# A change to a kernel

A Trainium2 kernel in raw Bass for eight cores. Each change is traced through the code before it is run; then its result is given, and at the end why.

## The inputs

From the reference program:

~~~python
kernel_name = 'mk_recurrent_d1_jaxref_4096_84cf19'
def setup_inputs(seed: int = 0):
    np.random.seed(seed)
    _w = jnp.asarray
    def _L0_attn_setup():
        import math
        import jax, jax.numpy as jnp
        import numpy as np
        NUM_HEADS = 32
        HIDDEN = 4096
        HEAD_DIM = HIDDEN // NUM_HEADS
        NEG_INF = -1e+30
        def _alibi_slopes(n: int) -> jnp.ndarray:
            cp2 = 2 ** math.floor(math.log2(n))
            base = 2.0 ** (-2.0 ** (-(math.log2(cp2) - 3)))
            slopes = base ** np.arange(1, cp2 + 1, dtype=np.float64)
            if cp2 != n:
                extra_base = 2.0 ** (-2.0 ** (-(math.log2(2 * cp2) - 3)))
                rem = min(cp2, n - cp2)
                extra = extra_base ** np.arange(1, 1 + 2 * rem, 2, dtype=np.float64)
                slopes = np.concatenate([slopes, extra])
            return jnp.asarray(slopes, dtype=jnp.float32)
        key = jax.random.key(seed)
        k1, k2, k3 = jax.random.split(key, 3)
        B, S = (2, 2048)
        hidden_states = jax.random.normal(k1, (B, S, HIDDEN), dtype=jnp.float32)
        Wqkv = jax.random.normal(k2, (HIDDEN, NUM_HEADS * HEAD_DIM + 2 * HEAD_DIM), dtype=jnp.float32) * 0.02
        Wo = jax.random.normal(k3, (HIDDEN, HIDDEN), dtype=jnp.float32) * 0.02
        return {'hidden_states': hidden_states, 'Wqkv': Wqkv, 'Wo': Wo}
    _L0_attn_in = _L0_attn_setup()
    def _L0_ffn_setup():
        import jax, jax.numpy as jnp
        import numpy as np
        HIDDEN = 4096
        INTER = 11008
        SPARSITY = 0.5
        def _ternary_weight(key, out_dim, in_dim, sparsity):
            k_mask, k_sign = jax.random.split(key)
            nonzero = jax.random.bernoulli(k_mask, 1.0 - sparsity, (out_dim, in_dim))
            sign = jnp.where(jax.random.bernoulli(k_sign, 0.5, (out_dim, in_dim)), 1.0, -1.0)
            return (nonzero * sign).astype(jnp.float32)
        key = jax.random.key(seed)
        kx, kg, ku, kd, ksg, ksu, ksd = jax.random.split(key, 7)
        x = jax.random.normal(kx, (4, 2048, HIDDEN), dtype=jnp.float32)
        Wg = _ternary_weight(kg, INTER, HIDDEN, SPARSITY)
        Wu = _ternary_weight(ku, INTER, HIDDEN, SPARSITY)
        Wd = _ternary_weight(kd, HIDDEN, INTER, SPARSITY)
        ag = jax.random.uniform(ksg, (INTER,), dtype=jnp.float32, minval=0.5, maxval=1.5) / np.sqrt(HIDDEN)
        au = jax.random.uniform(ksu, (INTER,), dtype=jnp.float32, minval=0.5, maxval=1.5) / np.sqrt(HIDDEN)
        ad = jax.random.uniform(ksd, (HIDDEN,), dtype=jnp.float32, minval=0.5, maxval=1.5) / np.sqrt(INTER)
        return {'x': x, 'Wg': Wg, 'Wu': Wu, 'Wd': Wd, 'ag': ag, 'au': au, 'ad': ad}
    _L0_ffn_in = _L0_ffn_setup()
    _d = {
        "L0_attn_hidden_states": _L0_attn_in["hidden_states"],
        "L0_attn_Wqkv": _L0_attn_in["Wqkv"],
        "L0_attn_Wo": _L0_attn_in["Wo"],
        "L0_ffn_Wg": _L0_ffn_in["Wg"],
        "L0_ffn_Wu": _L0_ffn_in["Wu"],
        "L0_ffn_Wd": _L0_ffn_in["Wd"],
        "L0_ffn_ag": _L0_ffn_in["ag"],
        "L0_ffn_au": _L0_ffn_in["au"],
        "L0_ffn_ad": _L0_ffn_in["ad"],
    }
    _x0 = _d["L0_attn_hidden_states"]
    _d["L0_attn_hidden_states"] = jax.random.normal(jax.random.fold_in(jax.random.key(seed), 1), (2, 4096, 4096), dtype=_x0.dtype)
    del _x0
    return _d
~~~

## The kernel

This version passes the check below. Parts that the changes do not touch are left out, as marked.

~~~python
import math
from contextlib import ExitStack
import numpy as np
import concourse.bass as bass
import concourse.mybir as mybir
from concourse.bass_utils import run_bass_kernel_spmd
F32 = mybir.dt.float32
BF16 = mybir.dt.bfloat16
AF = mybir.ActivationFunctionType
ALU = mybir.AluOpType
AX = mybir.AxisListType
B, S, HID, NH, DH, INTER = 2, 4096, 4096, 32, 128, 11008
HC = HID // 128
IC = INTER // 128
NBLK = S // 128
OWN = 32
TQ = NBLK * OWN
OTH = 128 - OWN
SCALE = 1.0 / math.sqrt(DH)
EPS = 1e-5
# ... lines 21 to 27 stand in the diff
LNM = 14
def _alibi_slopes(n=NH):
    cp2 = 2 ** math.floor(math.log2(n))
    base = 2.0 ** (-(2.0 ** (-(math.log2(cp2) - 3))))
    slopes = base ** np.arange(1, cp2 + 1, dtype=np.float64)
    if cp2 != n:
        extra_base = 2.0 ** (-(2.0 ** (-(math.log2(2 * cp2) - 3))))
        rem = min(cp2, n - cp2)
        extra = extra_base ** np.arange(1, 1 + 2 * rem, 2, dtype=np.float64)
# ... lines 37 to 39 left out
NCH = (16, 32)
def width(half, c):
    return 512 - 32 * (c - 16 * half) if c >= 16 * half else 512
UOFF = ([], [])
UTOT = []
for _h in (0, 1):
    _o = 0
    for _c in range(NCH[_h]):
        UOFF[_h].append(_o)
        _o += width(_h, _c)
# ... lines 50 to 55 stand in the diff
    if n % 2 == 1:
        return t
    return t // 2 if t % 2 == 0 else None
M = {}
_c = 16512
def _put(name, nbytes):
    global _c
    M[name] = _c
    _c = (_c + nbytes + 31) // 32 * 32
_put("ones_bf", 256); _put("I_bf", 256); _put("idf", 512)
# ... lines 66 to 71 stand in the diff
M["ktsb"] = 85376
M["vk"] = 93568
M["u0"] = 101760
M["u1"] = 119168
M["acc"] = 169344
M["mb"] = 173440
# ... lines 78 to 86 stand in the diff
M["wkv"] = 150912
M["xcv"] = 167296
assert M["xcv"] + 16384 <= M["at"]
M["atT"] = 101760
M["wo"] = 167296
M["sst"] = 183680
M["hA"] = 19840
M["hB"] = 191872
M["hC"] = 101760
M["wd"] = 159104
M["gE"] = 181632
M["sE"] = 183680
M["xE"] = 187776
assert M["xE"] + 4096 <= 191872 and M["hB"] + 18 * 2048 <= 229344
WDP = ((0, 22), (22, 44), (44, 65), (65, 86))
HLOADS = [("hA", 0, 10), ("hA", 10, 20), ("hA", 20, 30), ("hA", 30, 40),
          ("hB", 40, 49), ("hB", 49, 58),
          ("hC", 58, 67), ("hC", 67, 76), ("hC", 76, 86)]
S_BK = (4, 5)
PV_BK, RS_BK = 6, 7
def main_items():
    ffn = [(kind, ic) for ic in range(IC) for kind in ("g", "u")]
    items, done = ffn[:FIRST] + [("q", 0)], FIRST
# ... lines 110 to 116 stand in the diff
    return items + ffn[done:]
ITEMS = main_items()
NPAIR = 32 * len(ITEMS)
def other_runs(x):
    runs, o = [], 256 * x
    while o < 256 * (x + 1):
        blk, r = o // OTH, o % OTH
        n = min(OTH - r, 256 * (x + 1) - o)
        whole = (256 * (x + 1) - o) // OTH
        if r == 0 and whole > 1:
            runs.append((o - 256 * x, whole * OTH, blk, 0, whole))
            o += whole * OTH
        else:
            runs.append((o - 256 * x, n, blk, r, 1))
            o += n
    return runs
def x_buf(i):
    return i % 3 if i < 8 else i % 2
def x_turn(i):
# ... lines 136 to 141 stand in the diff
    def main(upto):
        nonlocal pos
        if upto > pos:
            ev.append(("m", pos, upto))
            pos = upto
    def release():
        nonlocal released
        if pending:
            ev.append(("gate", pending.pop()))
        while released < pos // 32:
            if ITEMS[released][0] == "u" and pending:
                ev.append(("gate", pending.pop()))
            ev.append(("rel", released))
            if ITEMS[released][0] == "g":
                pending.append(released)
            released += 1
    def turn(i, pairs, last):
        for g in range(8):
            if g == 7 and i + 1 < 32:
                ev.append(("ln", i + 1))
            ev.append(("tr", i, g))
            release()
            main(pos + (pairs if g < 7 else last))
    ev.append(("ln", 0))
    for i in range(8):
        ev.append(("nm", i))
        if i >= 4:
            ev.append(("mh", (i - 4) // 2, 0, 16 * (i % 2), 16 * (i % 2) + 16))
        turn(i, 0, 0)
        if i in (3, 7):
            ev.append(("kv", i // 4))
    ev.append(("mh", 0, 1, 0, 32))
    ev.append(("mh", 1, 1, 0, 32))
    pos = 64
    for i in range(8, 32):
        ev.append(("nm", i))
        turn(i, 1, LNM - 7)
        if i % 2 == 1:
            ev.append(("kv", 2 + (i - 8) // 2))
    for q in range(8):
        ev.append(("vt", q))
# ... lines 183 to 212 stand in the diff
    release()
    return ev
def build_nc():
    nc = bass.Bass("TRN2", target_bir_lowering=False)
    def din(name, shape):
        return nc.dram_tensor(name, shape, F32, kind="ExternalInput").ap()
    x_own = din("x_own", [TQ, HID])
    x_oth = din("x_oth", [S - TQ, HID])
    x_ownT = din("x_ownT", [HC, 128, TQ])
    wq4 = din("wq4", [NH, 128, HC, 128])
# ... lines 223 to 226 left out
    wo4 = din("wo4", [HC, 128, NH, 128])
# ... lines 228 to 231 left out
    maskd = din("maskd", [128, OWN])
# ... lines 233 to 235 left out
    at_d = nc.dram_tensor("at_d", [NH, 128, TQ], BF16, kind="Internal").ap()
    s_d = nc.dram_tensor("s_d", [HC, 128, TQ], F32, kind="Internal").ap()
    def sb(name, shape, dt, at=None, off=0):
        return nc.alloc_sbuf_tensor_at(name, shape, dt, offset=M[at or name] + off).ap()
    ones_bf = sb("ones_bf", [128, 128], BF16)
# ... lines 241 to 247 left out
    mask = sb("mask", [128, OWN], F32)
# ... lines 249 to 253 left out
    mx = sb("mx", [128, 4], F32)
    mhi = sb("mhi", [128, 4], BF16)
    mlo = sb("mlo", [128, 4], BF16)
    xn = sb("xn", [128, HC, TQ], BF16)
    ktsb = sb("ktsb", [128, S], BF16)
    vk = sb("vk", [128, NBLK, 128], BF16)
    ub = [sb("u0", [128, UTOT[0]], F32), sb("u1", [128, UTOT[1]], F32)]
    pb = [sb("p0", [128, 2 * UTOT[0]], BF16, at="u0"),
          sb("p1", [128, 2 * UTOT[1]], BF16, at="u1")]
    acc = sb("acc", [128, 2, 512], F32)
# ... lines 264 to 270 stand in the diff
    xtile = [sb(f"xtile{i}", [128, HID], F32, at="xtile", off=i * 16384) for i in (0, 1)]
    xtile.append(sb("xtile2", [128, HID], F32, at="xcv"))
    xntok = sb("xntok", [128, HID], BF16)
    vT = sb("vT", [128, S], BF16)
    wkv = sb("wkv", [128, 2, HC, 128], BF16)
    xcv = sb("xcv", [128, HC, 256], BF16)
    atT = sb("atT", [128, NH, TQ], BF16)
    wo = sb("wo", [128, 2, HC, 128], BF16)
    sst = sb("sst", [128, 2, TQ], F32)
# ... lines 280 to 287 left out
        reg = "hA" if ic < 40 else "hB" if ic < 58 else "hC"
        t, o = hreg[reg]
        return t[:, ic - o, 512 * half:512 * half + 512]
    ktv = ktsb.rearrange("d (j r) -> d j r", r=128)
    vTv = vT.rearrange("d (j r) -> d j r", r=128)
    P = nc.alloc_psum_tensor("P", [128, 8, 512], F32).ap()
    est = ExitStack()
    SM = {}
    names = ["c0", "c1", "c2", "c3", "c4", "c5", "c6", "c7", "ones",
# ... lines 297 to 303 stand in the diff
             "xl0", "xl1", "out0", "out1"]
    names += [f"hl{j}" for j in range(len(HLOADS))]
# ... lines 306 to 311 stand in the diff
            consts = ((idf, ident), (ag_t, agd), (au_t, aud), (ad_t, addv), (kpos, kposd),
                      (mask, maskd))
            for j, (dst, src) in enumerate(consts):
                q.dma_start(dst[:], src[:, :]).then_inc(SM[f"c{j}"], 16)
            def x_load(i):
                src = (x_own[i * 128:(i + 1) * 128, :] if i < 8
                       else x_oth[(i - 8) * 128:(i - 7) * 128, :])
# ... lines 319 to 331 stand in the diff
                                    ).then_inc(SM["atl"], 16)
            def h_store(ic):
                q.wait_ge(SM["h"], ic + 1)
                q.dma_start(h_d[ic, :, :], hst[:, ic % 2, :]).then_inc(SM[f"hd{ic % 2}"], 16)
            x_load(0)
            x_load(1)
            x_load(2)
            for ev in sched:
# ... lines 340 to 347 stand in the diff
            q.wait_ge(SM["hd1"], 16 * 43)
            q.wait_ge(SM["fm"], len(ITEMS))
            for j, (reg, lo, hi) in enumerate(HLOADS[:6]):
                t, o = hreg[reg]
                q.dma_start(t[:, lo - o:hi - o, :],
                            h_d[lo:hi, :, :].rearrange("c p t -> p c t")
                            ).then_inc(SM[f"hl{j}"], 16)
            for oc in range(HC):
                q.wait_ge(SM["oa"], oc + 1)
                q.wait_ge(SM["ob"], oc + 1)
                q.dma_start(s_d[oc, :, :], sst[:, oc % 2, :]).then_inc(SM[f"sd{oc % 2}"], 16)
            for j, (reg, lo, hi) in enumerate(HLOADS):
# ... lines 360 to 383 left out
        def _(g):
# ... lines 385 to 388 left out
            for k, (kind, idx) in enumerate(ITEMS):
                if k == 0:
                    g.wait_ge(SM["x0"], 32)
                elif k == 2:
                    g.wait_ge(SM["x0"], 48)
                elif k >= RING:
# ... lines 395 to 397 left out
            g.wait_ge(SM["at"], NU)
# ... lines 399 to 402 left out
                            ).then_inc(SM[f"wo{oc % 2}"], 16)
            g.wait_ge(SM["om"], HC)
            for oc in range(HC):
                for pc, (lo, hi) in enumerate(WDP):
                    if oc >= 1:
                        g.wait_ge(SM["dm"], 4 * (oc - 1) + pc + 1)
                    g.dma_start(wd[:, pc, 0:hi - lo, :], wd4[oc, :, lo:hi, :]
                                ).then_inc(SM[f"wd{pc}"], 16)
        @block.tensor
# ... lines 412 to 418 stand in the diff
                if k >= 2:
                    t.wait_ge(SM["trev"], k - 1)
                for c in range(4):
                    cc = 4 * g + c
                    ins = t.matmul(P[:, S_BK[k % 2], c * 128:(c + 1) * 128],
                                   xntok[:, cc * 128:(cc + 1) * 128], I_bf[:],
                                   start=True, stop=True)
                ins.then_inc(SM["trp"], 1)
            def kv(x):
# ... lines 428 to 431 left out
                for f in range(2):
                    for cc in range(HC):
                        if x < 2:
                            out = P[:, (PV_BK, RS_BK)[f], :]
                            rhs = xn[:, cc, 512 * x:512 * x + 512]
                        else:
                            out = P[:, (PV_BK, RS_BK)[f], 0:256]
                            rhs = xcv[:, cc, :]
                        ins = t.matmul(out, wkv[:, f, cc, :], rhs,
                                       start=(cc == 0), stop=(cc == HC - 1))
                    ins.then_inc(SM["kv"], 1)
            def vt(q):
# ... lines 444 to 448 left out
                for c in range(4):
                    j = 4 * q + c
                    ins = t.matmul(P[:, S_BK[q % 2], c * 128:(c + 1) * 128],
                                   vT[:, j * 128:(j + 1) * 128], I_bf[:], start=True, stop=True)
                ins.then_inc(SM["vtp"], 1)
            def main_half(k, half, lo, hi):
# ... lines 455 to 457 left out
                for cc in range(lo, hi):
                    ins = t.matmul(P[:, 2 * k + half, :], wring[:, k, cc, :],
                                   xn[:, cc, 512 * half:512 * half + 512],
                                   start=(cc == 0), stop=(cc == HC - 1))
                if half == 1 and hi == HC:
                    ins.then_inc(SM["fm"], 1)
            def main(lo, hi):
                for p in range(lo, hi):
                    k, cc = p // 32, p % 32
                    st = 2 * (k % 2)
                    if cc == 0:
                        t.wait_ge(SM[f"w{k % RING}"], 16 * (k // RING + 1))
                        if k >= 2:
                            kind, idx = ITEMS[k - 2]
                            t.wait_ge(SM[{"q": "qt", "g": "gg", "u": "h"}[kind]], idx + 1)
                    for half in range(2):
                        ins = t.matmul(P[:, st + half, :], wring[:, k % RING, cc, :],
                                       xn[:, cc, 512 * half:512 * half + 512],
# ... lines 476 to 548 stand in the diff
                elif ev[0] == "kv":
                    kv(ev[1])
                elif ev[0] == "vt":
                    vt(ev[1])
                elif ev[0] == "mh":
# ... lines 554 to 569 stand in the diff
            for oc in range(HC):
                t.wait_ge(SM[f"wo{oc % 2}"], 16 * (oc // 2 + 1))
                if oc >= 4:
                    t.wait_ge(SM["oa"], oc - 3)
                    t.wait_ge(SM["ob"], oc - 3)
                for cc in range(NH):
                    for half in range(2):
                        ins = t.matmul(P[:, (2 * oc + half) % 8, :], wo[:, oc % 2, cc, :],
                                       atT[:, cc, 512 * half:512 * half + 512],
                                       start=(cc == 0), stop=(cc == NH - 1))
                ins.then_inc(SM["om"], 1)
            t.wait_ge(SM["oa"], HC)
            t.wait_ge(SM["ob"], HC)
            first_ic = {lo: j for j, (_, lo, _) in enumerate(HLOADS)}
            for oc in range(HC):
                if oc >= 4:
                    t.wait_ge(SM["gE"], 2 * oc - 6)
                for pc, (lo, hi) in enumerate(WDP):
                    t.wait_ge(SM[f"wd{pc}"], 16 * (oc + 1))
                    for ic in range(lo, hi):
                        if oc == 0 and ic in first_ic:
                            t.wait_ge(SM[f"hl{first_ic[ic]}"], 16)
                        for half in range(2):
                            ins = t.matmul(P[:, 2 * (oc % 4) + half, :], wd[:, pc, ic - lo, :],
                                           hview(ic, half), start=(ic == 0), stop=(ic == IC - 1))
                            if ic == IC - 1 and half == 0:
                                ins.then_inc(SM["ea"], 1)
                    ins.then_inc(SM["dm"], 1)
# ... lines 598 to 603 stand in the diff
            nac = [0]
            def ln(i):
                v.wait_ge(SM[f"x{x_buf(i)}"], 16 * x_turn(i))
                for j in range(8):
                    ins = v.bn_stats(bst[:, i % 2, j * 6:(j + 1) * 6],
                                     xtile[x_buf(i)][:, j * 512:(j + 1) * 512])
                ins.then_inc(SM["bs"], 1)
                v.wait_ge(SM["bs"], i + 1)
                v.bn_aggr(mv[:, i % 2, :], bst[:, i % 2, :]).then_inc(SM["mvs"], 1)
# ... lines 613 to 615 left out
            def nm(i):
# ... lines 617 to 619 left out
                v.tensor_scalar(xntok[:], xtile[x_buf(i)][:], mv[:, i % 2, 0:1],
                                rstd[:, i % 2, 0:1], ALU.subtract, ALU.mult
                                ).then_inc(SM["xn"], 1)
            def head_bias(h):
                v.tensor_scalar(skp[:, h % 2, :], kpos[:], float(SLOPES[h]), None, ALU.mult
                                ).then_inc(SM["skp"], 1)
            def shift(n, c):
                half = n % 2
                N = width(half, c)
                o = UOFF[half][c]
                if c == 0:
                    v.wait_ge(SM["mbe"], n + 1)
# ... lines 632 to 645 stand in the diff
                    if n >= 2:
                        v.wait_ge(SM["tm"], n - 1)
                    ins = v.tensor_copy(acc[:, n % 2, :], ub[half][:, o:o + N])
                else:
                    v.wait_ge(SM["ac"], nac[0])
                    ins = v.tensor_tensor(acc[:, n % 2, 512 - N:512],
                                          acc[:, n % 2, 512 - N:512], ub[half][:, o:o + N],
                                          ALU.max)
                ins.then_inc(SM["ac"], 1)
                nac[0] += 1
# ... lines 656 to 690 stand in the diff
                v.scalar_tensor_tensor(sgs[:, :, :], sgs[:, :, :], 1.0, P[:, st:st + 2, :],
                                       ALU.add, ALU.mult).then_inc(SM["gg"], 1)
            def ffn(k, ic):
                st = 2 * (k % 2)
                v.wait_ge(SM["fm"], k + 1)
                v.wait_ge(SM["gg"], ic + 1)
                if ic >= 2:
                    v.wait_ge(SM[f"hd{ic % 2}"], 16 * (ic // 2))
                v.scalar_tensor_tensor(hst[:, ic % 2, :].rearrange("p (b k) -> p b k", k=512),
                                       P[:, st:st + 2, :], au_t[:, ic:ic + 1],
                                       sgs[:, :, :], ALU.mult, ALU.mult
                                       ).then_inc(SM["h"], 1)
            v.wait_ge(SM["c1"], 16)
            v.wait_ge(SM["c2"], 16)
            v.tensor_scalar(ag_t[:], ag_t[:], 0.5, None, ALU.mult).then_inc(SM["cs"], 1)
            v.wait_ge(SM["cs"], 1)
            v.tensor_tensor(au_t[:], au_t[:], ag_t[:], ALU.mult).then_inc(SM["cs"], 1)
            v.wait_ge(SM["cs"], 2)
            head_bias(0)
            for ev in sched:
                if ev[0] == "ln":
# ... lines 712 to 724 stand in the diff
                    ffn(ev[1], ITEMS[ev[1]][1])
            for oc in range(HC):
                v.wait_ge(SM["om"], oc + 1)
                if oc >= 2:
                    v.wait_ge(SM[f"sd{oc % 2}"], 16 * (oc // 2))
                v.tensor_copy(sst[:, oc % 2, 512:1024], P[:, (2 * oc + 1) % 8, :]
                              ).then_inc(SM["ob"], 1)
            for e in range(2 * HC):
                oc, half = e // 2, e % 2
                v.wait_ge(SM["gE"], e + 1)
                v.wait_ge(SM[f"sl{half}"], 16 * (oc + 1))
                v.tensor_tensor(sE[:, half, :], gE[:], sE[:, half, :], ALU.mult
# ... lines 737 to 739 left out
                v.tensor_tensor(xE[:, half, :], xE[:, half, :], sE[:, half, :], ALU.add
                                ).then_inc(SM["o"], 1)
        @block.scalar
        def _(s):
# ... lines 744 to 753 left out
            def tr(i, g):
# ... lines 755 to 763 left out
                s.activation(dst, P[:, S_BK[k % 2], :].rearrange("p (c t) -> p c t", t=128),
                             AF.Copy).then_inc(SM["trev"], 1)
            def kv(x):
                for f, dst in ((0, ktv), (1, vTv)):
                    s.wait_ge(SM["kv"], 2 * x + f + 1)
                    bk = (PV_BK, RS_BK)[f]
                    if x < 2:
                        d = dst[:, 16 * x:16 * x + 16, 0:OWN]
                        src = P[:, bk, :].rearrange("d (j r) -> d j r", r=OWN)
                        ins = s.activation(d, src, AF.Copy)
                    else:
                        for first, n, blk, r, nb in other_runs(x - 2):
                            d = dst[:, blk:blk + nb, OWN + r:OWN + r + n // nb]
                            src = P[:, bk, first:first + n].rearrange("d (j r) -> d j r", j=nb)
                            ins = s.activation(d, src, AF.Copy)
                    ins.then_inc(SM["kve"], 1)
            def vt(q):
                s.wait_ge(SM["vtp"], q + 1)
                s.activation(vk[:, 4 * q:4 * q + 4, :],
                             P[:, S_BK[q % 2], :].rearrange("p (c d) -> p c d", d=128),
                             AF.Copy).then_inc(SM["vte"], 1)
            def qt_out(k, h):
                s.wait_ge(SM["fm"], k + 1)
                if h >= 2:
                    s.wait_ge(SM["s"], 48 * (h - 1))
                s.activation(qt[:, h % 2, :].rearrange("p (b k) -> p b k", k=512),
                             P[:, 2 * (k % 2):2 * (k % 2) + 2, :], AF.Copy,
# ... lines 791 to 807 stand in the diff
                N = width(half, c)
                o = UOFF[half][c]
# ... lines 810 to 826 stand in the diff
                if ic >= 1:
                    s.wait_ge(SM["h"], ic)
                s.activation(sgs[:, :, :], P[:, st:st + 2, :], AF.Tanh,
                             scale=ag_t[:, ic:ic + 1]).then_inc(SM["sil"], 1)
            for ev in sched:
                if ev[0] == "ln":
                    ln(ev[1])
                elif ev[0] == "tr":
                    tr(ev[1], ev[2])
                elif ev[0] == "kv":
# ... lines 837 to 845 stand in the diff
                elif ev[0] == "rel" and ITEMS[ev[1]][0] == "g":
                    ffn(ev[1], ITEMS[ev[1]][1])
            for oc in range(HC):
                s.wait_ge(SM["om"], oc + 1)
                if oc >= 2:
                    s.wait_ge(SM[f"sd{oc % 2}"], 16 * (oc // 2))
                s.activation(sst[:, oc % 2, 0:512], P[:, (2 * oc) % 8, :], AF.Copy
                             ).then_inc(SM["oa"], 1)
            for e in range(2 * HC):
# ... lines 855 to 864 left out
                s.activation(gE[:], P[:, 2 * (oc % 4) + half, :], AF.Silu,
# ... lines 866 to 868 left out
def _rows(c):
    b, p = c // 4, c % 4
    blk = 128 * np.arange(NBLK)[:, None]
    own = blk + OWN * p + np.arange(OWN)[None, :]
    rest = np.concatenate([np.arange(OWN * p), np.arange(OWN * (p + 1), 128)])
    return b, own.reshape(-1), (blk + rest[None, :]).reshape(-1)
def _stage(inputs):
# ... lines 876 to 883 left out
    shared = {
        "wq4": lay(Wqkv[:, :HID].reshape(HC, 128, NH, 128).transpose(2, 1, 0, 3)),
# ... lines 886 to 889 left out
        "wo4": lay(Wo.reshape(NH, 128, HC, 128).transpose(2, 1, 0, 3)),
# ... lines 891 to 896 left out
    for c in range(8):
        b, own, oth = _rows(c)
        keys = np.concatenate([own.reshape(NBLK, OWN), oth.reshape(NBLK, OTH)], axis=1)
        qpos = own.reshape(NBLK, OWN)[0]
        xo = x[b][own]
        in_maps.append({
# ... lines 903 to 922 left out
~~~

## The check

Each version is built for the chip and then run in the instruction-level simulator with its race detector on. The run must end, and the outputs must be finite and agree with the reference within bounds. A version can fail by a data race, a semaphore race, a deadlock, NaN or inf, wrong values, a read of memory that it has not written, or a refusal by the build. The simulator fills memory that was never written with NaN and refuses most reads of bytes that still belong to an earlier tile.

## Change 1, to the kernel above

~~~diff
--- before.py
+++ after.py
@@ -21,7 +21,8 @@
 NEG = -1e30
 NU = 2 * NH
 SLOTS = 32
-LAG = 4
+BOFF = 6
+WOFF = BOFF + 4
 RING = 4
 TAIL = 5
 FIRST = 12
@@ -50,6 +51,8 @@
     UTOT.append(_o)
 def cum(n):
     return 48 * (n // 2) + 16 * (n % 2)
+def rcum(n):
+    return 12 * (n // 2) + 4 * (n % 2)
 def slot_chunk(n, t):
     if n < 0 or n >= NU:
         return None
@@ -66,6 +69,7 @@
 _put("ag_t", 344); _put("au_t", 344); _put("ad_t", 128)
 _put("kpos", 128); _put("skp", 256); _put("mask", 128)
 _put("bst", 384); _put("mv", 16); _put("varp", 8); _put("lcol", 8); _put("rstd", 8)
+_put("zz", 64); _put("i32", 256)
 _put("mx", 16); _put("mhi", 8); _put("mlo", 8)
 assert _c <= 19840, _c
 M["xn"] = 19840
@@ -78,9 +82,11 @@
 M["qt"] = 177536
 M["rz"] = 181632
 M["at"] = 183680
+M["rlo"] = 184704
 M["wring"] = 185728
 M["sgs"] = 218496
 M["hst"] = 222592
+M["pvs"] = 226688
 M["xtile"] = 101760
 M["xntok"] = 134528
 M["vT"] = 142720
@@ -110,7 +116,7 @@
     start = 32 * (FIRST + 1)
     total = 32 * (len(ffn) + NH - TAIL) - start
     for h in range(1, NH):
-        at = start + total * (2 * h - 1) // (NU + 1)
+        at = start + int(total * (2 * h - 0.7) / (NU + 1.3))
         upto = (at // 32 - 1 - h) // 2 * 2
         items += ffn[done:upto] + [("q", h)]
         done = upto
@@ -136,6 +142,9 @@
     return sum(x_buf(j) == x_buf(i) for j in range(i + 1))
 def x_after(i):
     return next((j for j in range(i + 1, 32) if x_buf(j) == x_buf(i)), None)
+def s_banks(sched):
+    uses = [ev for ev in sched if ev[0] in ("a", "top", "spr", "cmb")]
+    return uses, {use: k for k, use in enumerate(uses)}
 def schedule():
     ev = []
     pos, released, pending = 0, 0, []
@@ -183,30 +192,69 @@
         main(pos + 1)
     main(32 * (FIRST + 1))
     release()
-    bound = 12
+    last = 32 * (NU + 1) + WOFF + 4
+    plan, cost, cols = [], [], []
+    for g in range(last):
+        p, t = g // 32, g % 32
+        head, mid, tail, w, pe = [], [], [], 350, 0
+        wn, wc = (g - WOFF) // 32 - 1, slot_chunk((g - WOFF) // 32 - 1, (g - WOFF) % 32)
+        if t == WOFF % 32 and 1 <= p - 1 <= NU:
+            head += [("pvc", p - 2), ("rh", p - 2)]
+            w += 700
+        c = slot_chunk(p, t)
+        if c is not None:
+            head.append(("a", p, c))
+            w += 350 + int(1.04 * width(p % 2, c))
+            pe += width(p % 2, c)
+        if g >= 1:
+            c0 = slot_chunk((g - 1) // 32, (g - 1) % 32)
+            if c0 is not None:
+                mid.append(("g", (g - 1) // 32, c0))
+        if t == 0 and p % 2 == 0 and p // 2 + 1 < NH and p < NU:
+            mid.append(("hb", p // 2 + 1))
+        if t == 3 and 1 <= p <= NU:
+            mid.append(("mx", p - 1))
+            w += 1300
+        if t == WOFF + 3 and 1 <= p - 1 <= NU:
+            mid.append(("nrm", p - 2))
+            w += 4200
+        bn, bc = (g - BOFF) // 32 - 1, slot_chunk((g - BOFF) // 32 - 1, (g - BOFF) % 32)
+        if bc is not None:
+            mid.append(("b", bn, bc))
+            w += 160 + int(1.04 * width(bn % 2, bc))
+        if c is not None and c >= 16 * (p % 2):
+            mid.append(("k", p, c))
+            w += 190
+        if t == 2 and 1 <= p <= NU:
+            tail.append(("top", p - 1))
+            pe += 2100
+        if t == 4 and 1 <= p <= NU:
+            tail.append(("spr", p - 1))
+            pe += 1050
+        if t == WOFF + 1 and 1 <= p - 1 <= NU:
+            tail.append(("cmb", p - 2))
+            pe += 1024
+        if wc is not None:
+            tail.append(("w", wn, wc))
+            pe += width(wn % 2, wc)
+            if wc % 4 == 3:
+                tail.append(("r", wn, wc // 4))
+                pe += width(wn % 2, wc - 3) + 200
+        plan.append((head + mid, tail))
+        cost.append(w)
+        cols.append(pe)
     start = pos
     total = NPAIR - start - 32 * TAIL
-    for n in range(NU + 1):
-        base = start + total * n // (NU + 1)
-        share = start + total * (n + 1) // (NU + 1) - base - bound
-        load = []
-        for t in range(SLOTS):
-            w = 300
-            for m in (n - 1, n):
-                c = slot_chunk(m, t)
-                w += 0 if c is None else width(m % 2, c)
-            load.append(w)
-        acc = 0
-        for t in range(SLOTS):
-            ev.append(("pair", n, t))
-            release()
-            acc += load[t]
-            main(base + share * acc // sum(load))
-        main(base + share + 8)
-        ev.append(("top", n))
+    whole, done_w, done_pe = 1024 * total + sum(cols), 0, 0
+    for (before, behind), w, pe in zip(plan, cost, cols):
+        ev.extend(before)
         release()
-        main(base + share + bound)
-        ev.append(("spread", n))
+        done_w += w
+        done_pe += pe
+        want = start + (whole * done_w // sum(cost) - done_pe) // 1024
+        main(max(pos, min(start + total, want)))
+        ev.extend(behind)
+    main(start + total)
     while pos < NPAIR:
         main(min(NPAIR, (pos // 32 + 1) * 32))
         release()
@@ -264,7 +312,11 @@
     mb = sb("mb", [128, 2, 512], F32)
     qt = sb("qt", [128, 2, TQ], BF16)
     rz = sb("rz", [128, 512], F32)
-    at = sb("at", [128, 2, 512], BF16)
+    at = sb("at", [128, 512], BF16)
+    rlo = sb("rlo", [128, 512], BF16)
+    pvs = sb("pvs", [128, 512], F32)
+    zz = sb("zz", [128, 32], BF16)
+    i32 = sb("i32", [128, 128], BF16)
     wring = sb("wring", [128, RING, HC, 128], BF16)
     sgs = sb("sgs", [128, 2, 512], F32)
     hst = sb("hst", [128, 2, TQ], BF16)
@@ -297,7 +349,7 @@
              "x0", "x1", "x2", "bs", "mvs", "stat", "ln", "rstd", "xn", "trp", "trev", "wkv", "kv",
              "kve", "vtp", "vte",
              "qt", "skp", "s", "u", "mk", "ac", "acc", "tm", "mxr", "mh", "mx",
-             "mbp", "mbe", "w", "p", "pv", "rs", "rz", "at", "atd0", "atd1",
+             "mbp", "mbe", "w", "p", "pv", "rs", "pvc", "rh", "rl", "rt", "cbe", "rz", "at", "atd",
              "w0", "w1", "w2", "w3", "fm", "sil", "gg", "cs", "h", "hd0", "hd1",
              "atl", "wo0", "wo1", "om", "oa", "ob", "sd0", "sd1",
              "wd0", "wd1", "wd2", "wd3", "ea", "dm", "gE", "gs", "o", "sl0", "sl1",
@@ -306,6 +358,9 @@
     for s_ in names:
         SM[s_] = est.enter_context(nc.semaphore("s_" + s_))
     sched = schedule()
+    s_uses, s_turn = s_banks(sched)
+    def s_bank(*use):
+        return P[:, S_BK[s_turn[use] % 2], :]
     with nc.Block() as block:
         @block.sync
         def _(q):
@@ -319,13 +374,12 @@
                 q.dma_start(xtile[x_buf(i)][:], src).then_inc(SM[f"x{x_buf(i)}"], 16)
             def at_store(m):
                 q.wait_ge(SM["at"], m + 1)
-                q.dma_start(at_d[m // 2, :, 512 * (m % 2):512 * (m % 2) + 512], at[:, m % 2, :]
-                            ).then_inc(SM[f"atd{m % 2}"], 16)
+                q.dma_start(at_d[m // 2, :, 512 * (m % 2):512 * (m % 2) + 512], at[:]
+                            ).then_inc(SM["atd"], 16)
                 if m == NU - 1:
-                    q.wait_ge(SM["atd0"], 16 * NH)
-                    q.wait_ge(SM["atd1"], 16 * NH)
+                    q.wait_ge(SM["atd"], 16 * NU)
                     q.wait_ge(SM["pv"], cum(NU))
-                    q.wait_ge(SM["rs"], NU)
+                    q.wait_ge(SM["rs"], rcum(NU))
                     for j in range(8):
                         q.dma_start(atT[:, 4 * j:4 * j + 4, :],
                                     at_d[4 * j:4 * j + 4, :, :].rearrange("h d t -> d h t")
@@ -340,8 +394,8 @@
                 if ev[0] == "nm" and x_after(ev[1]) is not None:
                     q.wait_ge(SM["xn"], ev[1] + 1)
                     x_load(x_after(ev[1]))
-                elif ev[0] == "spread" and ev[1] >= 1:
-                    at_store(ev[1] - 1)
+                elif ev[0] == "nrm":
+                    at_store(ev[1])
                 elif ev[0] == "rel" and ITEMS[ev[1]][0] == "u":
                     h_store(ITEMS[ev[1]][1])
             q.wait_ge(SM["hd0"], 16 * 43)
@@ -412,7 +466,7 @@
         def _(t):
             t.wait_ge(SM["c6"], 16)
             t.wait_ge(SM["c0"], 16)
-            t.wait_ge(SM["ones"], 1)
+            t.wait_ge(SM["ones"], 3)
             def tr(i, g):
                 k = 8 * i + g
                 t.wait_ge(SM["xn"], i + 1)
@@ -476,73 +530,76 @@
                                        start=(cc == 0), stop=(cc == HC - 1))
                     if cc == HC - 1:
                         ins.then_inc(SM["fm"], 1)
+            def take_bank(*use):
+                k = s_turn[use]
+                if k >= 2:
+                    prev = s_uses[k - 2]
+                    if prev[0] == "a":
+                        t.wait_ge(SM["u"], cum(prev[1]) + prev[2] + 1)
+                    elif prev[0] == "top":
+                        t.wait_ge(SM["mxr"], prev[1] + 1)
+                    elif prev[0] == "spr":
+                        t.wait_ge(SM["mbe"], prev[1] + 1)
+                    else:
+                        t.wait_ge(SM["cbe"], prev[1] + 1)
+                return s_bank(*use)
             def score(n, c):
                 h, half = n // 2, n % 2
-                k = cum(n) + c
                 N = width(half, c)
                 if c == 0:
                     t.wait_ge(SM["qt"], h + 1)
                     if n == 0:
                         t.wait_ge(SM["vte"], 8)
-                    else:
-                        t.wait_ge(SM["mxr"], n)
-                elif c == 1 and n >= 1:
-                    t.wait_ge(SM["mbe"], n)
-                if k >= 2:
-                    t.wait_ge(SM["u"], k - 1)
-                t.matmul(P[:, S_BK[k % 2], 0:N], ktsb[:, c * 128:(c + 1) * 128],
+                bank = take_bank("a", n, c)
+                t.matmul(bank[:, 0:N], ktsb[:, c * 128:(c + 1) * 128],
                          qt[:, h % 2, 512 * half + 512 - N:512 * half + 512],
                          start=True, stop=True).then_inc(SM["s"], 1)
             def weigh(n, c):
                 half = n % 2
-                k = cum(n) + c
                 N = width(half, c)
                 first, last_c = c == 0, c == NCH[half] - 1
-                t.wait_ge(SM["p"], k + 1)
+                t.wait_ge(SM["p"], cum(n) + c + 1)
                 if first and n >= 1:
-                    t.wait_ge(SM["at"], n)
+                    t.wait_ge(SM["pvc"], n)
                 pr = pb[half][:, 2 * UOFF[half][c]:2 * UOFF[half][c] + N]
                 t.matmul(P[:, PV_BK, 512 - N:512], vk[:, c, :], pr, start=first, stop=last_c
                          ).then_inc(SM["pv"], 1)
-            def row_sums(n):
+            def row_sums(n, r):
                 half = n % 2
-                if n >= 1:
-                    t.wait_ge(SM["rz"], n)
-                for c in range(NCH[half]):
+                if r == 0 and n >= 1:
+                    t.wait_ge(SM["rl"], n)
+                work = [(c, c % 4, r == 0 and (half == 1 or c == 0), ones_bf[:, 0:32])
+                        for c in range(4 * r, 4 * r + 4)]
+                if half == 0 and r == 0:
+                    work[1:1] = [(0, g, True, zz[:]) for g in (1, 2, 3)]
+                for c, g, first, wts in work:
                     N = width(half, c)
                     o = 2 * UOFF[half][c]
-                    ins = t.matmul(P[:, RS_BK, 512 - N:512], ones_bf[:], pb[half][:, o:o + N],
-                                   start=(c == 0), stop=(c == NCH[half] - 1))
+                    ins = t.matmul(P[32 * g:32 * g + 32, RS_BK, 512 - N:512], wts,
+                                   pb[half][:, o:o + N], start=first, stop=(c >= NCH[half] - 4))
                 ins.then_inc(SM["rs"], 1)
+            def combine(n):
+                t.wait_ge(SM["rl"], n + 1)
+                bank = take_bank("cmb", n)
+                t.matmul(bank, i32[:], at[:], start=True, stop=False)
+                t.matmul(bank, i32[:], rlo[:], start=False, stop=True).then_inc(SM["rt"], 1)
             def top(n):
                 t.wait_ge(SM["acc"], n + 1)
-                t.wait_ge(SM["u"], cum(n + 1))
+                bank = take_bank("top", n)
                 for b in range(4):
-                    ins = t.transpose(P[:, S_BK[0], b * 128:(b + 1) * 128],
+                    ins = t.transpose(bank[:, b * 128:(b + 1) * 128],
                                       acc[:, n % 2, b * 128:(b + 1) * 128], idf[:])
                 ins.then_inc(SM["tm"], 1)
             def spread(n):
                 t.wait_ge(SM["mx"], n + 1)
+                bank = take_bank("spr", n)
                 for b in range(4):
-                    o = P[:, S_BK[1], b * 128:(b + 1) * 128]
+                    o = bank[:, b * 128:(b + 1) * 128]
                     t.matmul(o, mhi[:, b:b + 1].to_broadcast([128, 128]), I_bf[:],
                              start=True, stop=False)
                     ins = t.matmul(o, mlo[:, b:b + 1].to_broadcast([128, 128]), I_bf[:],
                                    start=False, stop=True)
                 ins.then_inc(SM["mbp"], 1)
-            def pair(n, s_):
-                c = slot_chunk(n, s_)
-                if c is not None:
-                    score(n, c)
-                if n >= 1 and s_ >= LAG:
-                    c = slot_chunk(n - 1, s_ - LAG)
-                    if c is not None:
-                        weigh(n - 1, c)
-            def flush(n):
-                for s_ in range(SLOTS - LAG, SLOTS):
-                    c = slot_chunk(n, s_)
-                    if c is not None:
-                        weigh(n, c)
             for ev in sched:
                 if ev[0] == "tr":
                     tr(ev[1], ev[2])
@@ -554,16 +611,18 @@
                     main_half(*ev[1:])
                 elif ev[0] == "m":
                     main(ev[1], ev[2])
-                elif ev[0] == "pair":
-                    pair(ev[1], ev[2])
+                elif ev[0] == "a":
+                    score(ev[1], ev[2])
                 elif ev[0] == "top":
-                    if ev[1] < NU:
-                        top(ev[1])
-                    if ev[1] >= 1:
-                        flush(ev[1] - 1)
-                        row_sums(ev[1] - 1)
-                elif ev[0] == "spread" and ev[1] < NU:
+                    top(ev[1])
+                elif ev[0] == "spr":
                     spread(ev[1])
+                elif ev[0] == "cmb":
+                    combine(ev[1])
+                elif ev[0] == "w":
+                    weigh(ev[1], ev[2])
+                elif ev[0] == "r":
+                    row_sums(ev[1], ev[2])
             t.wait_ge(SM["atl"], 16 * 8)
             t.wait_ge(SM["h"], IC)
             t.wait_ge(SM["gg"], IC)
@@ -598,6 +657,8 @@
         @block.vector
         def _(v):
             v.memset(ones_bf[:], 1.0).then_inc(SM["ones"], 1)
+            v.memset(zz[:], 0.0).then_inc(SM["ones"], 1)
+            v.memset(i32[:], 1.0 / 32).then_inc(SM["ones"], 1)
             v.wait_ge(SM["c4"], 16)
             v.wait_ge(SM["c5"], 16)
             nmk = [0]
@@ -632,14 +693,17 @@
                     v.wait_ge(SM["ac"], cum(n + 1))
                 v.tensor_tensor(ub[half][:, o:o + N], ub[half][:, o:o + N],
                                 mb[:, n % 2, 512 - N:512], ALU.subtract).then_inc(SM["w"], 1)
+            def masked(n, c):
+                o = UOFF[n % 2][c]
+                v.wait_ge(SM["u"], cum(n) + c + 1)
+                v.tensor_tensor(ub[n % 2][:, o:o + OWN], ub[n % 2][:, o:o + OWN], mask[:],
+                                ALU.add).then_inc(SM["mk"], 1)
             def greatest(n, c):
                 half = n % 2
                 N = width(half, c)
                 o = UOFF[half][c]
                 v.wait_ge(SM["u"], cum(n) + c + 1)
                 if c >= 16 * half:
-                    v.tensor_tensor(ub[half][:, o:o + OWN], ub[half][:, o:o + OWN], mask[:],
-                                    ALU.add).then_inc(SM["mk"], 1)
                     nmk[0] += 1
                     v.wait_ge(SM["mk"], nmk[0])
                 if c == 0:
@@ -656,35 +720,26 @@
                 if c == NCH[half] - 1:
                     v.wait_ge(SM["ac"], nac[0])
                     v.nop().then_inc(SM["acc"], 1)
-            def pair(n, s_):
-                if n < NU and s_ == 0 and n % 2 == 0 and n // 2 + 1 < NH:
-                    head_bias(n // 2 + 1)
-                if n >= 1:
-                    c = slot_chunk(n - 1, s_)
-                    if c is not None:
-                        shift(n - 1, c)
-                c = slot_chunk(n, s_)
-                if c is not None:
-                    greatest(n, c)
             def top(n):
                 v.wait_ge(SM["tm"], n + 1)
                 if n >= 1:
                     v.wait_ge(SM["mbp"], n)
-                v.tensor_reduce(mx[:], P[:, S_BK[0], :].rearrange("p (b k) -> p b k", k=128),
+                v.tensor_reduce(mx[:], s_bank("top", n).rearrange("p (b k) -> p b k", k=128),
                                 AX.X, ALU.max).then_inc(SM["mxr"], 1)
                 v.wait_ge(SM["mxr"], n + 1)
                 v.tensor_copy(mhi[:], mx[:]).then_inc(SM["mh"], 1)
                 v.wait_ge(SM["mh"], n + 1)
                 v.tensor_tensor(mlo[:], mx[:], mhi[:], ALU.subtract).then_inc(SM["mx"], 1)
+            def sums_low(m):
+                v.wait_ge(SM["rh"], m + 1)
+                v.tensor_tensor(rlo[:], P[:, RS_BK, :], at[:], ALU.subtract
+                                ).then_inc(SM["rl"], 1)
             def norm(m):
-                v.wait_ge(SM["rs"], m + 1)
-                v.reciprocal(rz[:], P[:, RS_BK, :]).then_inc(SM["rz"], 1)
+                v.wait_ge(SM["cbe"], m + 1)
+                v.reciprocal(rz[:], rz[:]).then_inc(SM["rz"], 1)
                 v.wait_ge(SM["rz"], m + 1)
-                v.wait_ge(SM["pv"], cum(m + 1))
-                if m >= 2:
-                    v.wait_ge(SM[f"atd{m % 2}"], 16 * (m // 2))
-                v.tensor_tensor(at[:, m % 2, :], P[:, PV_BK, :], rz[:], ALU.mult
-                                ).then_inc(SM["at"], 1)
+                v.wait_ge(SM["pvc"], m + 1)
+                v.tensor_tensor(at[:], pvs[:], rz[:], ALU.mult).then_inc(SM["at"], 1)
             def gate(k, ic):
                 st = 2 * (k % 2)
                 v.wait_ge(SM["sil"], ic + 1)
@@ -712,13 +767,20 @@
                     ln(ev[1])
                 elif ev[0] == "nm":
                     nm(ev[1])
-                elif ev[0] == "pair":
-                    pair(ev[1], ev[2])
-                elif ev[0] == "top":
-                    if ev[1] < NU:
-                        top(ev[1])
-                    if ev[1] >= 1:
-                        norm(ev[1] - 1)
+                elif ev[0] == "k":
+                    masked(ev[1], ev[2])
+                elif ev[0] == "g":
+                    greatest(ev[1], ev[2])
+                elif ev[0] == "hb":
+                    head_bias(ev[1])
+                elif ev[0] == "b":
+                    shift(ev[1], ev[2])
+                elif ev[0] == "mx":
+                    top(ev[1])
+                elif ev[0] == "rh":
+                    sums_low(ev[1])
+                elif ev[0] == "nrm":
+                    norm(ev[1])
                 elif ev[0] == "gate":
                     gate(ev[1], ITEMS[ev[1]][1])
                 elif ev[0] == "rel" and ITEMS[ev[1]][0] == "u":
@@ -791,17 +853,15 @@
                              scale=SCALE).then_inc(SM["qt"], 1)
             def biased(n, c):
                 h, half = n // 2, n % 2
-                k = cum(n) + c
                 N = width(half, c)
                 o = UOFF[half][c]
-                s.wait_ge(SM["s"], k + 1)
+                s.wait_ge(SM["s"], cum(n) + c + 1)
                 if c == 0:
                     s.wait_ge(SM["skp"], h + 1)
                 if n >= 2:
                     s.wait_ge(SM["pv"], cum(n - 2) + c + 1)
-                    if c == 0:
-                        s.wait_ge(SM["rs"], n - 1)
-                s.activation(ub[half][:, o:o + N], P[:, S_BK[k % 2], 0:N], AF.Identity,
+                    s.wait_ge(SM["rs"], rcum(n - 2) + c // 4 + 1)
+                s.activation(ub[half][:, o:o + N], s_bank("a", n, c)[:, 0:N], AF.Identity,
                              bias=skp[:, h % 2, c:c + 1]).then_inc(SM["u"], 1)
             def expo(n, c):
                 half = n % 2
@@ -810,17 +870,22 @@
                 s.wait_ge(SM["w"], cum(n) + c + 1)
                 s.activation(pb[half][:, 2 * o:2 * o + N], ub[half][:, o:o + N], AF.Exp
                              ).then_inc(SM["p"], 1)
-            def pair(n, s_):
-                c = slot_chunk(n, s_)
-                if c is not None:
-                    biased(n, c)
-                if n >= 1:
-                    c = slot_chunk(n - 1, s_)
-                    if c is not None:
-                        expo(n - 1, c)
+            def weighed(m):
+                s.wait_ge(SM["pv"], cum(m + 1))
+                if m >= 1:
+                    s.wait_ge(SM["at"], m)
+                s.activation(pvs[:], P[:, PV_BK, :], AF.Copy).then_inc(SM["pvc"], 1)
+            def sums_high(m):
+                s.wait_ge(SM["rs"], rcum(m + 1))
+                if m >= 1:
+                    s.wait_ge(SM["atd"], 16 * m)
+                s.activation(at[:], P[:, RS_BK, :], AF.Copy).then_inc(SM["rh"], 1)
+            def sums_out(m):
+                s.wait_ge(SM["rt"], m + 1)
+                s.activation(rz[:], s_bank("cmb", m), AF.Copy).then_inc(SM["cbe"], 1)
             def spread(n):
                 s.wait_ge(SM["mbp"], n + 1)
-                s.activation(mb[:, n % 2, :], P[:, S_BK[1], :], AF.Copy).then_inc(SM["mbe"], 1)
+                s.activation(mb[:, n % 2, :], s_bank("spr", n), AF.Copy).then_inc(SM["mbe"], 1)
             def ffn(k, ic):
                 st = 2 * (k % 2)
                 s.wait_ge(SM["fm"], k + 1)
@@ -837,9 +902,17 @@
                     kv(ev[1])
                 elif ev[0] == "vt":
                     vt(ev[1])
-                elif ev[0] == "pair":
-                    pair(ev[1], ev[2])
-                elif ev[0] == "spread" and ev[1] < NU:
+                elif ev[0] == "a":
+                    biased(ev[1], ev[2])
+                elif ev[0] == "b":
+                    expo(ev[1], ev[2])
+                elif ev[0] == "pvc":
+                    weighed(ev[1])
+                elif ev[0] == "rh":
+                    sums_high(ev[1])
+                elif ev[0] == "cmb":
+                    sums_out(ev[1])
+                elif ev[0] == "spr":
                     spread(ev[1])
                 elif ev[0] == "rel" and ITEMS[ev[1]][0] == "q":
                     qt_out(ev[1], ITEMS[ev[1]][1])
~~~

### Trace

Step 1, the hunks in order.
- Constants: `LAG` goes; `BOFF = 6` and `WOFF = 10` arrive; `rcum` counts 4 groups per even n and 8 per odd n.
- SBUF: `zz`, `i32`, `rlo` and `pvs` are new; `at` shrinks to one slot.
- `main_items` moves the q items; `s_banks` numbers the a, top, spr and cmb uses of banks 4 and 5.
- `schedule` becomes a plan over g in 0..2093 with events a, g, k, b, mx, top, spr, pvc, rh, cmb, nrm, w, r, hb.
- Semaphores: `pvc, rh, rl, rt, cbe, atd` are new; `atd0/1` go.
- Sync: `at_store` runs on "nrm". Tensor: `take_bank`, quadrant row sums, `combine`. Vector: `masked`, `sums_low`, new `norm`. Scalar: `weighed`, `sums_high`, `sums_out`.

Step 2, SBUF bytes. The small area starts at 16512. It reaches 17536 after idf, 18368 after ad_t, 18880 after mask and 19392 after rstd. With zz 64 and i32 256 it is 19712, and mx, mhi and mlo bring 19808, against the limit 19840. `at` is 183680..184704 and `rlo` ends at 185728, where `wring` begins. `hst` ends at 226688 and `pvs` ends at 228736, below 229376.

Step 3, does `pvs` collide with hB, which spans 191872..228736? The hB loads follow `at_store(63)` on the sync queue, and that waits `at` >= 64, which `norm(63)` raises after reading `pvs`. The wo loads cover acc, mb, qt and rz, behind `g.wait_ge(SM["at"], NU)`. Ordered.

Step 4, range of the plan. `last` = 32·65+14 = 2094, so g = 2093 is p = 65, t = 13 and emits nrm(63). pvc(63) and rh(63) come at t = 10, cmb(63) at t = 11. The first are pvc(0) at g = 74 and nrm(0) at g = 77. top runs n = 0..63. The r events fire at wc = 3, 7, ..., 4 or 8 per n, matching `rcum`.

Step 5, can any wait name a later event in the shared order? Take window p with m = p−2.
- w(m, last) falls at 32p+9 at the latest; pvc(m) and rh(m) at 32p+10 head.
- w(m+1, 0) is at 32p+10 tail and waits `pvc` m+1, just issued; r(m+1, 0) comes later and needs `rl` m+1.
- cmb at t = 11 needs `rl`; nrm at t = 13 needs `cbe`.
- top(n) at t = 2 needs acc, raised by g(n, last) at t = 0 of that window at the latest. mx is at t = 3, spr at t = 4, b(n, 0) at t = 6 needs `mbe`.
- biased(n, c) waits `rs` for group c//4 of n−2. For odd n, c = 4r runs at 32n+4r and the group ends at 32n−22+4r+3. For even n the figures are 32n+8r and 32n+8r−16.
Every producer stands earlier, so no cycle appears here.

Step 6, the q items. `qt_out` for h waits `s` >= 48(h−1), so a release that follows a(2h−3, 31) is safe, while a(2h, 0) needs `qt` h+1. Total is 5952 pairs. Summed costs come to about 3.23 million, summed PE columns to about 1.57 million. At the start of window 2h the plan has issued about 184.85h−46 pairs; `at` allows 182.3h−64 as the latest finish of q h.
- h = 1: 138 against 118. About 20 pairs of slack cover the one-step lag of `release()`.
- h = 31, lower side: `at` = 6003, at//32 = 187, upto = 154, item 185, finishing at 5536 past start. Window 60 starts near 5499, so the release comes after it.
- h = 30: finish 5376 against 5314.
The slack narrows slowly but does not vanish. A step adds some 3 pairs, about 15 at worst, so the drain of item k−2 is released before item k starts.

Step 7, banks 4 and 5. `take_bank` for turn k waits the reader of turn k−2: `u` for scores, `mxr`, `mbe` or `cbe`. Each counter rises in issue order on one engine. The first score waits `vte` 8, after the last vt evacuation. Readers use `s_bank` with the same key, so no bank is read while it is rewritten.

Step 8, the row sums. For odd n, r = 0 has c = 0..3, all width 512 and start=True, one per quadrant. For even n, c = 0 starts quadrant 0, and the inserted `(0, g, True, zz[:])` writes zeros over all 512 columns of quadrants 1..3 before c = 1..3 accumulate widths 480, 448, 416. Could one start erase another quadrant's sum? The Trainium skill's PSUM page states that the clear covers the bank times the quadrants the matmul writes, so groups in different quadrants are independent. It also allows different column tiles into one bank, and all four share the full 128-row tile. Output starts 0, 32, 64, 96 with M = 32 are legal by its TensorE page.

Step 9, combine. Each quadrant holds 32 equal rows of its partial sum. i32 = 1/32 over 128 rows gives the four-quadrant sum on every partition. `at` carries the bf16 high part and `rlo` the remainder, so precision survives.

Step 10, buffer reuse.
- `at`: `sums_high(m)` waits `atd` 16m, so the previous store has left; `norm(m)` overwrites after `cbe`, which follows `rt`. One store in flight keeps `atd` unambiguous.
- `rlo`: rewritten after vector saw `cbe` in norm(m−1).
- `rz`: scalar writes after `weighed(m)` waited `at` >= m. `pvs` has the same wait.
- RS bank: tensor restarts on `rl`, which follows `rh`; PV bank restarts on `pvc`. Scalar and vector reads of bank 7 are serialised by `rh`.
- p chunks: biased waits both `pv` and its `rs` group; zz reads chunk 0 inside group 0.

Step 11, vector neighbours. `masked` is issued one step before its `greatest`, and `nmk` equals the number of masked chunks then. `shift` waits `ac` cum(n+1), which includes those. hb at t = 0 follows g(p−1, 31), whose `u` wait shows the old skp reads finished. mb[n%2] is rewritten at 32(n+1)+4, after scalar's expo(n−2, last) at 32n+5 waited on the last shift.

Step 12, the exit. `at_store(63)` waits atd 16·64, pv and rs totals before atT overwrites u0 and u1. Output projection waits `atl`, so banks 4..7 are idle. `ones` >= 3 covers zz and i32.

Step 13, weighing. No fault was found. The riskiest new access is the quadrant accumulation in bank 7, closed by the zz starts and the `rl` wait; the second is q placement, closed by the counts of step 6. The forecast is a pass, with residual risk in the builder's handling of column tiles.

Verdict before the run: it passes the check (chance of passing: 82 in 100).

### Result

The version passed the check.

## Why change 1 passed

A near version deadlocked:

~~~text
DeadlockException: Deadlock detected!
simulate(): machine quiescent with 5 timeline(s) still parked — deadlock:
  Core 0: ACT waits for PE, PE waits for ACT.
  Core 0: ACT is stuck at I-53254 (EventSemaphore, just before kernel.py:851): s_s (Sem127) is 909 and must be >= 912. PE I-17497 (Matmult, kernel.py:554) would add 1, but comes 1 instruction after I-17496, where PE is stuck; 626 more instructions would add to it.
  Core 0: PE is stuck at I-17496 (EventSemaphore, just before kernel.py:554): s_u (Sem128) is 907 and must be >= 908. ACT I-53259 (Activation, kernel.py:864) would add 1, but comes 5 instructions after I-53254, where ACT is stuck; 628 more instructions would add to it.
[cut]
~~~

From that version to this one:

~~~diff
--- before.py
+++ after.py
@@ -117,5 +117,5 @@
     total = 32 * (len(ffn) + NH - TAIL) - start
     for h in range(1, NH):
-        at = start + int(total * (2 * h - 1.5) / (NU + 1.3))
+        at = start + int(total * (2 * h - 0.7) / (NU + 1.3))
         upto = (at // 32 - 1 - h) // 2 * 2
         items += ffn[done:upto] + [("q", h)]
@@ -193,5 +193,5 @@
     main(32 * (FIRST + 1))
     release()
-    last = 32 * NU + WOFF + 35
+    last = 32 * (NU + 1) + WOFF + 4
     plan, cost, cols = [], [], []
     for g in range(last):
~~~

The tightest place is where each `q` item falls in the plan. `qt_out` for head h waits `s` >= 48(h-1), so a release that follows score (2h-3, 31) is safe on that side. Score (2h, 0) waits `qt` >= h+1, so the release must also precede that. This rule comes from the code.

The line `int(total * (2 * h - 0.7) / (NU + 1.3))` keeps both sides. With `total` 5952, the `q` item of head 20 ends 3520 pairs past start, while window 38 begins near 3466. Rounding loses fewer than 64 pairs, so the early side keeps about 103 - 2.55h, some 24 at h = 31.

With `2 * h - 1.5`, that item ends at 3456, about 16 pairs before window 38, which begins near 3472 in the near version because its shorter `last` leaves the cost of `nrm(63)` out of the sum. The message shows it: ACT needs `s_s` >= 912 = 48·19, so h = 20, and has 909. PE stands at score (37, 29), waiting for `s_u` 908, the evacuation of (37, 27), which ACT has queued behind `qt_out`. Each engine waits for the other.

The near version's `last` is 2093, so g stops at 2092 and `nrm(63)`, due at g = 2093, is missing. `at` could not reach 64, a later hang (not run).

On a chip. No chip run of this version is shown, and a pass in the simulator leaves that open.

The trace in hindsight. The forecast was right. Step 6 decided it: it named both bounds on each `q` release, and its counts (5952 pairs, 184.85h-46, 5536 against 5499, 5376 against 5314) recount correctly. It tried the early side only at h = 30 and 31; the near version broke at h = 20, where this version has about 54 pairs. Step 4 rightly places nrm(63) at g = 2093. The pass settles, for the simulator, the closing doubt about column tiles in one bank.

To carry over. When a software-pipelined schedule places a producer item by a formula, check for every index, rounding included, that its release falls after the last use it waits for and before the first use that waits for it; also check that the loop's end still emits the last event.
